# A change to a kernel

A Trainium2 kernel in Tile. Each change is traced through the code before it is run; then its result is given, and at the end why.

## The inputs

The reference program's inputs, by name, type and shape:

~~~text
x: float32 [4, 512, 512]
ctx_512: float32 [4, 512, 128]
g_xattn: float32 [2]
g_ffn: float32 [2]
L0_xattn_Wq: float32 [128, 128]
L0_xattn_Wk: float32 [128, 128]
L0_xattn_gamma_raw: float32 []
L0_ffn_router_w: float32 [512, 8]
L0_ffn_w_gate: float32 [8, 512, 256]
L0_ffn_w_up: float32 [8, 512, 256]
L0_ffn_w_down: float32 [8, 256, 512]
L0_ffn_sw_gate: float32 [512, 512]
L0_ffn_sw_up: float32 [512, 512]
L0_ffn_sw_down: float32 [512, 512]
L1_xattn_W_k: float32 [128, 128]
L1_xattn_b_k: float32 [128]
L1_xattn_ln_gamma: float32 [512]
L1_xattn_ln_beta: float32 [512]
L1_ffn_ln1_w: float32 [512]
L1_ffn_ln2_w: float32 [512]
L1_ffn_Wq: float32 [512, 512]
L1_ffn_Wk: float32 [512, 512]
L1_ffn_Wv: float32 [512, 512]
L1_ffn_Wo: float32 [512, 512]
L1_ffn_A: float32 [512, 16]
L1_ffn_B: float32 [16, 2048]
L1_ffn_W_in_base: float32 [2048, 512]
L1_ffn_W_up_base: float32 [2048, 512]
L1_ffn_W_down: float32 [512, 2048]
~~~

## The kernel

This version passes the check below. Parts that the changes do not touch are left out, as marked.

~~~python
from contextlib import ExitStack
import concourse.bass as bass
import concourse.tile as tile
from concourse import mybir
from concourse.masks import make_identity
from concourse._compat import with_exitstack
F32 = mybir.dt.float32
FR = mybir.dt.float32r
BF16 = mybir.dt.bfloat16
I32 = mybir.dt.int32
AF = mybir.ActivationFunctionType
ALU = mybir.AluOpType
AX = mybir.AxisListType
PSUM = bass.MemoryType.PSUM
DRAM = bass.MemoryType.DRAM
DVE = mybir.EngineType.DVE
FMAX = 3.4028234663852886e38
BIG = 3.0e38
BELOW = -(2.0**118)
NB = 4
S = 512
D = 512
C = 128
TT = S // 128
DC = D // 128
NT = NB * TT
E = 8
HE = 256
CAP = 576
LATE = 4
SOON = 256
FAR = 1.0e6
TOPK = int(512 * 0.3)
FF = 2048
NCH = FF // 128
G = 2
R = 16
NH = 16
HD = 32
SIM0 = 1.0 / (32.0**0.5 * 4.0)
SIM1 = 512.0**-0.5
QSCALE = 1.0 / HD**0.5
MID = TOPK - 4.5
GAINS = (1.0, 0.7, 0.45, 0.35)
SH_NOW = (4, 2, 2, 2)
SPLITS = (0, 0, 0, 8)
SPLITS_B = 2
EARLY = 5
PX = PN = PR = 0
ZN_V = True
XWP = (2, 1, 1, 1)
LOW_P = 0
PUTS = (2, 2, 2, 2)
WARM = 9
HOLD = ('weights', 'keys', 'stats', 'mask', 'search')
PW = 0
HLO = ()
VPV = False
YA = False
NP = (0, 0, 0, 0)
PRE = True
HSG = ()
PLAN = [
# ... lines 64 to 111 left out
def flamingo_kernel(ctx: ExitStack, tc: tile.TileContext, t: dict, out: bass.AP):
    nc = tc.nc
    def pool(stack, name, space=None, side=None):
        kw = {"space": space} if space is not None else {}
        return stack.enter_context(tc.tile_pool(name=name, bufs=1, side=side, reuse_waits="tile", **kw))
    const = pool(ctx, "const")
    small = pool(ctx, "small")
    dram = pool(ctx, "dram", DRAM)
    ppool = pool(ctx, "ppool")
    def page(k, name, dt=F32):
        return ppool.tile([128, DC, S], dt, tag=f"P{k}", name=name)
    def f32(ap):
        return ap.bitcast(F32)
    def split(raw, hi, lo, eng, eng2=None):
        if eng is nc.gpsimd:
            eng.tensor_scalar(hi, raw, 1.0, 0.0, ALU.mult, ALU.add)
        elif eng is nc.scalar:
            eng.copy(hi, raw)
        else:
            eng.tensor_copy(hi, raw)
        return (eng2 or eng).tensor_tensor(lo, raw, f32(hi), ALU.subtract)
    def mm3(ps, lhs, rhs, n, start=True, stop=True):
        i, last = 0, 3 * n - 1
        for k in range(n):
            (lh, ll), (rh, rl) = lhs(k), rhs(k)
            for a, b in ((lh, rh), (lh, rl), (ll, rh)):
                nc.tensor.matmul(ps, lhsT=a, rhs=b, start=start and i == 0, stop=stop and i == last)
                i += 1
    wq0 = const.tile([128, 2, C], F32, name="wq0")
    nc.sync.dma_start(wq0[:, 0], t["l0_wqT"])
    nc.scalar.dma_start(wq0[:, 1], t["l0_wkT"])
    sc = const.tile([128, 5], F32, name="sc")
# ... lines 144 to 146 left out
    ln1w = const.tile([128, DC], F32, name="ln1w")
    ln2w = const.tile([128, DC], F32, name="ln2w")
# ... lines 149 to 152 left out
    ident = const.tile([128, 128], F32, name="ident")
    make_identity(nc, ident)
    ones_b = const.tile([128, 128], BF16, name="ones_b")
    nc.gpsimd.memset(ones_b, 1.0)
    tri_b = const.tile([128, 128], BF16, name="tri_b")
# ... lines 158 to 160 left out
        pattern=[[1, 128]], channel_multiplier=-1,
    )
    iota8 = const.tile([128, 8], F32, name="iota8")
    for j in range(8):
        nc.gpsimd.memset(iota8[:, j : j + 1], float(j))
    mhalf = const.tile([128, 2 * TT], F32, name="mhalf")
    nc.gpsimd.memset(mhalf, -0.5)
    th = const.tile([128, 4], F32, name="th")
    nc.scalar.activation(th, sc[:, 0:4], AF.Tanh)
    gm = const.tile([128, 1], F32, name="gm")
# ... lines 171 to 173 left out
    ca = const.tile([128, 1], F32, name="ca")
    nc.vector.tensor_scalar(ca, gm, -1.0, 1.0, ALU.mult, ALU.add)
    nc.vector.tensor_tensor(ca, ca, g_x0, ALU.mult)
    gh, ghm = (const.tile([128, 1], F32, name=n) for n in ("gh", "ghm"))
    nc.vector.tensor_scalar(gh, g_f0, 0.5, None, ALU.mult)
    nc.vector.tensor_scalar(ghm, g_f0, -0.5, None, ALU.mult)
    cb = const.tile([128, 1], F32, name="cb")
    nc.vector.scalar_tensor_tensor(cb, gm, 0.25, g_x0, ALU.mult, ALU.mult)
    def row_stats(b, name):
        mv = small.tile([128, TT, 2], F32, tag="mv", bufs=2, name=f"mv_{name}")
        for i in range(TT):
            st = small.tile([128, 6], F32, tag="st", bufs=4, name=f"st_{name}_{i}")
            nc.vector.bn_stats(st, x[b][:, i, :])
            nc.vector.bn_aggr(mv[:, i, :], st)
        return mv
    def rsqrt(v, name, steps=3):
        n = v.shape[1]
        r = small.tile([128, n], F32, tag=f"rs{n}", bufs=4, name=f"rs_{name}")
        u = small.tile([128, n], F32, tag=f"rq_u{n}", bufs=2, name=f"rq_u_{name}")
        half = small.tile([128, n], I32, tag=f"rq_h{n}", bufs=2, name=f"rq_h_{name}")
        nc.vector.tensor_scalar(half, v.bitcast(I32), 1, None, ALU.logical_shift_right)
        nc.vector.tensor_scalar(r.bitcast(I32), half, -1.0, 1597463007.0, ALU.mult, ALU.add)
        for _ in range(steps):
            nc.vector.tensor_tensor(u, r, r, ALU.mult)
            nc.vector.scalar_tensor_tensor(u, u, -0.5, v, ALU.mult, ALU.mult)
            nc.vector.scalar_tensor_tensor(r, u, 1.5, r, ALU.add, ALU.mult)
        return r
    def rstd(mv, terms, name):
        n = len(terms)
        v = small.tile([128, 2 * TT], F32, tag="rp_v", bufs=2, name=f"rp_v_{name}")[:, 0 : n * TT]
        for k, (a, b) in enumerate(terms):
            nc.gpsimd.tensor_scalar(v[:, k * TT : (k + 1) * TT], mv[:, :, 1], a, b, ALU.mult, ALU.add)
        r = small.tile([128, 2 * TT], F32, tag="rp_r", bufs=2, name=f"rp_r_{name}")[:, 0 : n * TT]
        nc.gpsimd.tensor_tensor(r, v, mhalf[:, 0 : n * TT], ALU.pow)
        return r
    def minus_mean(mv, r, name):
        o = small.tile([128, TT], F32, tag="off", bufs=4, name=f"off_{name}")
        nc.gpsimd.tensor_tensor(o, mv[:, :, 0], r, ALU.mult)
        nc.gpsimd.tensor_scalar(o, o, -1.0, 0.0, ALU.mult, ALU.add)
        return o
    zg = dram.tile([E * CAP, D], F32, name="zg")
    yg = dram.tile([E * CAP, D], F32, name="yg")
    zd = dram.tile([NB * S, D], F32, name="zd")
    fb = dram.tile([NB * S, D], F32, name="fb")
    wqk = dram.tile([2, 2, 128, DC, D], F32, name="wqk")
    awd = dram.tile([2, 128, DC, 272], F32, name="awd")
    qk_d = dram.tile([NB, 4, 2, 2, 128, S], F32, name="qk_d")
    mT_d = dram.tile([NB, 64, S], F32, name="mT_d")
    wff = dram.tile([NCH, 128, 2, 3, 512], F32, name="wff")
    b_d = dram.tile([64, FF], F32, name="b_d")
    kv_d = dram.tile([NB, 128, 2, S], F32, name="kv_d")
    hr_d = dram.tile([NB, 2, 128, DC, S], F32, name="hr_d")
    xr_d = dram.tile([NB, 128, TT, D], F32, name="xr_d")
    rows_g = const.tile([128, NB, TT, 2], I32, name="rows_g")
    w2 = const.tile([128, NB, TT, 2], F32, name="w2")
    beyond_w = const.tile([128, NB, TT, E], F32, name="beyond_w")
    seen = const.tile([128, E], BF16, name="seen")
    nc.gpsimd.memset(seen, 0.0)
    past = const.tile([128, 1], F32, name="past")
    nc.gpsimd.memset(past, 0.0)
    def load_ff(n, k, raw):
        if k < 2:
            nc.sync.dma_start(raw, t[("W_inT", "W_upT")[k]][:, :, n * 128 : (n + 1) * 128])
            for c in range(DC):
                nc.scalar.mul(raw[:, c], raw[:, c], ln2w[:, c : c + 1])
        else:
            nc.sync.dma_start(raw.rearrange("p c n -> p (c n)"), t["W_dnT"][:, n])
        return raw.rearrange("p c n -> p (c n)")
    def split_ff(n, k, pl, stage, tag, bufs):
        raw = load_ff(n, k, stage(f"wff_{n}_{k}", [128, DC, 128]))
        hl = pl.tile([128, 2, 512], FR, tag=tag, bufs=bufs, name=f"wffs_{n}_{k}")
        split(raw, hl[:, 0], hl[:, 1], nc.gpsimd)
        nc.sync.dma_start(wff[n, :, :, k], f32(hl))
    later = [(split_ff, n, k) for n in range(EARLY) for k in range(3)]
    def halve(n, pl, stage, tag="whl", bufs=2):
        for f, *args in later[:n]:
            f(*args, pl, stage, tag, bufs)
        del later[:n]
    sw_ = ExitStack()
    if True:
        pw = pool(sw_, "pw")
        def wpage(name, shape, dt=FR):
            return pw.tile(shape, dt, tag="W", bufs=12, name=name)
        def stage(name, shape):
            return pw.tile(shape, F32, tag="wr", bufs=3, name=name)
# ... lines 259 to 261 left out
        def ps_tile(name, tag="ps"):
            return psa.tile([128, 512], F32, tag=tag, bufs=2, name=name)
        far = pa.tile([128, S], BF16, tag="junka", name="far")
        nc.vector.memset(far, 0.0)
        bad32 = pa.tile([128, 32], F32, name="bad32")
        nc.vector.memset(bad32, 0.0)
        ctx_of, of_batch, so_of, mark = {}, {}, {}, {}
        def load_ctx0(b):
            ctx_of[b] = pa.tile([128, S], F32, tag="ctxT", bufs=2, name=f"ctxT_{b}")
            nc.sync.dma_start(ctx_of[b], t["ctxT"][b])
        load_ctx0(0)
        load_ctx0(1)
        warm = psa.tile([128, 512], F32, tag="gu", bufs=2, name="warm")
        for _ in range(WARM):
# ... lines 276 to 278 left out
        wk1T = pa.tile([128, C], F32, name="wk1T")
        nc.sync.dma_start(wk1T, t["l1_wkT"])
        bk_col = pa.tile([128, 1], F32, name="bk_col")
        nc.sync.dma_start(bk_col, t["b_k"].rearrange("(d o) -> d o", o=1))
        bk_row = pa.tile([128, C], F32, name="bk_row")
        nc.sync.dma_start(bk_row, t["b_k"].partition_broadcast(128))
        rw = pa.tile([128, DC, E], F32, name="rw")
        nc.sync.dma_start(rw, t["router_w"])
        rw2 = [pa.tile([128, DC, 72], FR, name=f"rw2_{h}") for h in range(2)]
# ... lines 288 to 292 left out
        def prepare_weights():
            wo = [wpage(f"wo_{c}", [128, 2, D], F32) for c in range(2)]
            wv = [wpage(f"wv_{c}", [128, 2, D], F32) for c in range(2)]
            a_raw = pa.tile([128, DC, R], F32, name="a_raw")
# ... lines 297 to 301 left out
            bd = pa.tile([128, 4, 4, R], F32, name="bd")
            nc.gpsimd.memset(bd, 0.0)
            a2 = pa.tile([128, DC, R], F32, name="a2")
            nc.gpsimd.tensor_tensor(a2, a_raw, ln2w.unsqueeze(2).to_broadcast([128, DC, R]), ALU.mult)
            ps = psa.tile([128, 512], F32, tag="gu", bufs=2, name="woa")
# ... lines 307 to 316 left out
            for c in range(DC):
                ps = psa.tile([128, 512], F32, tag="gu", bufs=2, name=f"wva_{c}")
# ... lines 319 to 323 left out
                af = pa.tile([128, S], F32, tag="sg", bufs=2, name=f"af_{c}")
                nc.scalar.mul(af[:, 0:256], ps[:, 0:256], ln1w[:, c : c + 1])
                nc.gpsimd.tensor_scalar(af[:, 256:272], a2[:, c, :], 1.0, 0.0, ALU.mult, ALU.add)
                ah = pa.tile([128, 2, D], FR, tag="h", bufs=4, name=f"ah_{c}")[:, :, 0:272]
# ... lines 328 to 330 left out
            b_raw = pa.tile([128, FF // 8], F32, name="b_raw")
            nc.sync.dma_start(b_raw, t["B"].rearrange("r (q n) -> (r q) n", q=8))
            b_hl = pa.tile([128, 2, S], FR, tag="h", bufs=4, name="b_hl")[:, :, 0 : FF // 8]
# ... lines 334 to 353 left out
        def search(bs, nv, bn=False):
            T = len(bs) * TT
            key = "_".join(map(str, bs))
            def sm(tag, dt=F32, shape=(), bufs=1):
                return small.tile([128, 2 * TT, *shape], dt, tag=tag, bufs=bufs, name=f"{tag}_{key}")[:, 0:T]
# ... lines 359 to 362 left out
            for n, b in enumerate(bs):
                qk = []
                cT = ctx_of[b]
                for w in range(2):
                    ps = ps_tile(f"x0qk_{b}_{w}", "sr")
                    nc.tensor.matmul(ps, lhsT=wq0[:, w], rhs=cT, start=True, stop=True)
                    sb = pa.tile([128, S], F32, tag=f"x0{w}T", name=f"x0{w}T_{b}")
                    nc.scalar.copy(sb, ps)
                    qk.append(sb)
                raw = pa.tile([128, TT, S], F32, tag="raw", bufs=2, name=f"raw_{b}")
                raws.append(raw)
                for i in range(TT):
# ... lines 375 to 379 left out
                    if bn:
                        nc.scalar.copy(raw[:, i, :], ps)
                        st = small.tile([128, 6], F32, tag="st", bufs=4, name=f"st_s_{b}_{i}")
                        nc.vector.bn_stats(st, ps)
                        nc.vector.bn_aggr(mv[:, k, :], st)
                    else:
                        nc.scalar.activation(raw[:, i, :], ps, AF.Identity, accum_out=s1[:, k : k + 1])
                        junk = pa.tile([128, S], BF16, tag="junka", name=f"jq_{b}_{i}")
# ... lines 388 to 402 left out
            def score(k):
                return raws[k // TT][:, k % TT, :]
            for n, gain in enumerate(GAINS):
                for k in range(T):
                    if k < nv:
                        junk = pa.tile([128, S], BF16, tag="junkv", bufs=2, name=f"jv_{key}_{n}_{k}")
# ... lines 409 to 412 left out
                    else:
                        junk = pa.tile([128, S], BF16, tag="junka", name=f"ja_{key}_{n}_{k}")
# ... lines 415 to 430 left out
            for k in range(T):
                sign = pa.tile([128, S], BF16, tag="junkv", bufs=2, name=f"sign_{key}_{k}")
# ... lines 433 to 435 left out
                low = pa.tile([128, S], F32, tag="low", bufs=2, name=f"low_{key}_{k}")
# ... lines 437 to 448 left out
            badT = small.tile([32, 128], F32, tag="s_bT", name=f"s_bT_{key}")
            for p in range(0, 128, 32):
                nc.vector.transpose(badT[:, p : p + 32], bad32[p : p + 32])
            flag_i = small.tile([32, 1], I32, tag="s_fi", name=f"s_fi_{key}")
# ... lines 453 to 465 left out
        def search_all(score, thr, T, flag_i, key):
# ... lines 467 to 470 left out
            with tc.If(go > 0):
                m8 = small.tile([128, 8], F32, tag="f_m8", name=f"f_m8_{key}")
                low = pa.tile([128, S], F32, tag="low", bufs=2, name=f"f_low_{key}")
# ... lines 474 to 484 left out
        def stats0(bs, act=False):
            n = len(bs) * TT
            key = "_".join(map(str, bs))
            def sm(tag, shape=()):
                return small.tile([128, 2 * TT, *shape], F32, tag=tag, bufs=2, name=f"{tag}_{key}")[:, 0:n]
            mv = sm("mv0", (2,))
            v = sm("v0")
            if act:
                s1, s2, nm = sm("s0_1"), sm("s0_2"), sm("s0_n")
                for k in range(n):
                    junk = pa.tile([128, S], BF16, tag="junka", name=f"jx_{key}_{k}")
                    nc.scalar.activation(junk, x[bs[k // TT]][:, k % TT, :], AF.Identity, accum_out=s1[:, k : k + 1])
                nc.vector.tensor_scalar(nm, s1, -1.0 / D, None, ALU.mult)
                for k in range(n):
                    junk = pa.tile([128, S], BF16, tag="junka", name=f"jy_{key}_{k}")
# ... lines 500 to 503 left out
            else:
                for k in range(n):
                    st = small.tile([128, 6], F32, tag="st", bufs=4, name=f"st_x0_{key}_{k}")
# ... lines 507 to 510 left out
            so = small.tile([128, 2, 2 * TT], F32, tag="so", bufs=3, name=f"so_{key}")[:, :, 0:n]
# ... lines 512 to 519 left out
        def scale0(b):
            so = so_of.pop(b)
            for i in range(TT):
                nc.gpsimd.tensor_scalar(
                    x[b][:, i, :], x[b][:, i, :], so[:, 0, i : i + 1], so[:, 1, i : i + 1], ALU.mult, ALU.add
                )
        def masked(b):
            raw, thr = of_batch.pop(b)
            work = pa.tile([128, TT, S], F32, tag="work", bufs=2, name=f"work_{b}")
            for i in range(TT):
                nc.scalar.activation(work[:, i, :], raw[:, i, :], AF.Tanh, scale=SIM0 / 2)
                nc.gpsimd.tensor_scalar(work[:, i, :], work[:, i, :], cb, cb, ALU.mult, ALU.add)
                nc.vector.scalar_tensor_tensor(
                    work[:, i, :], raw[:, i, :], thr[:, i : i + 1], work[:, i, :], ALU.is_ge, ALU.mult
                )
            return work
        def xattn0(b, work):
            for i in range(TT):
                (nc.vector if i >= XWP[b] else nc.gpsimd).tensor_tensor(x[b][:, i, :], x[b][:, i, :], work[:, i, :], ALU.add)
                pt = ps_tile(f"at_{b}_{i}")
                for j in range(TT):
                    nc.tensor.transpose(
                        pt[:, j * 128 : (j + 1) * 128], work[:, j, i * 128 : (i + 1) * 128], ident
                    )
                nc.vector.tensor_tensor(x[b][:, i, :], pt, x[b][:, i, :], ALU.add)
        def normalised(b, work):
# ... lines 546 to 548 left out
            else:
                v = small.tile([128, TT], F32, tag="rq_v", bufs=2, name=f"rq_v_f0_{b}")
# ... lines 551 to 554 left out
            else:
                zT = (page(6, f"zTh_{b}", FR), pa.tile([128, DC, S], FR, tag="zTl", name=f"zTl_{b}"))
# ... lines 557 to 573 left out
        def router(b, zT, zn):
# ... lines 575 to 581 left out
            def sm(shape, tag, dt=F32, bufs=1):
                return pa.tile(shape, dt, tag=tag, bufs=bufs, name=f"{tag}_{b}")
            lgT = pa.tile([128, S], F32, tag="low", bufs=2, name=f"r_lgT_{b}")
# ... lines 585 to 647 left out
            for i in range(TT):
                for k in range(2):
                    waiting.append((zn[i], rows_s[:, i, k : k + 1]))
        def put(n):
            for src, at in waiting[:n]:
                p = nc.gpsimd.indirect_dma_start(
                    out=zg[:], out_offset=bass.IndirectOffsetOnAxis(ap=at, axis=0),
                    in_=src, in_offset=None, bounds_check=E * CAP - 1, oob_is_err=False,
                ).ins
                if puts:
                    tc.declare_no_dep(p, group="puts", reason="no two tokens share a row")
                tc.add_to_no_dep_group("puts", p)
                puts.append(p)
            del waiting[:n]
        def keys(b):
            cT = ctx_of.pop(b)
            ps = psa.tile([128, 512], F32, tag="acc", bufs=2, name=f"kvT_{b}")
            nc.tensor.matmul(ps, lhsT=wk1T, rhs=cT, start=True, stop=True)
            both = pa.tile([128, 2, S], F32, tag="h", bufs=4, name=f"kvs_{b}")
            nc.scalar.activation(both[:, 0], ps, AF.Identity, bias=bk_col)
            ps = psa.tile([128, 512], F32, tag="acc", bufs=2, name=f"kv_{b}")
# ... lines 669 to 678 left out
        def shared(b, zT):
            hs = []
            for n in range(4):
                cols = slice(n * 128, (n + 1) * 128)
                ps2 = []
                for w in ("sw_gate", "sw_up"):
                    ps = psa.tile([128, 512], F32, tag="gu", bufs=2, name=f"{w}_{b}_{n}")
# ... lines 686 to 690 left out
                sg = pa.tile([128, S], F32, tag="sg", bufs=2, name=f"sg0_{b}_{n}")
                nc.scalar.activation(sg, ps2[0], AF.Silu)
                nc.vector.tensor_tensor(sg, sg, ps2[1], ALU.mult)
                h = pa.tile([128, 2, S], FR, tag="h", bufs=4, name=f"h0_{b}_{n}")
# ... lines 695 to 700 left out
            for i in range(TT):
                tok = slice(i * 128, (i + 1) * 128)
                acc = psa.tile([128, 512], F32, tag="acc", bufs=2, name=f"acc0_{b}_{i}")
# ... lines 704 to 706 left out
        work, zT, zn, units = {}, {}, {}, {}
        def do(step):
            what, b, *n = step
            if what in HOLD and 0 in mark:
                with ExitStack() as held:
                    if what in HSG and "sg" in mark:
                        held.enter_context(tc.issue_after(mark["sg"]))
                    if what == "stats" and "zT" in mark:
                        held.enter_context(tc.issue_after(mark["zT"]))
                    for ins in mark[0].values():
                        held.enter_context(tc.issue_after(ins))
                    return do_(step)
            return do_(step)
# ... lines 720 to 757 left out
        for step in PLAN:
            if step[0] == "if":
                search_all(*st)
            else:
                st = do(step) or st
        put(len(waiting))
        sa.close()
        def expert_weights(e, eng, eng2):
            w = {}
            for n in ("w_gate", "w_up", "w_down"):
                raw = stage(f"{n}_{e}", [128, 1024])
                nc.sync.dma_start(raw, t[n][:, e].rearrange("p c n -> p (c n)"))
                hi, lo = wpage(f"{n}h_{e}", [128, 1024]), wpage(f"{n}l_{e}", [128, 1024])
                split(raw, hi, lo, eng, eng2)
                w[n] = (hi, lo)
            return w
        MORE = max(SOON, CAP - SOON)
        def expert_rows(e, r0, r1):
            rows = r1 - r0
            zT = pb.tile([128, 2, DC, MORE], FR, tag="zT", bufs=2, name=f"zgT_{e}_{r0}")
            for i in range(0, rows, 128):
                n = min(128, rows - i)
                z = pb.tile([128, D], F32, tag="z", bufs=3, name=f"zr_{e}_{r0}_{i}")
# ... lines 781 to 788 left out
        def expert(e, w, r0, r1, zT):
            rows = r1 - r0
            hs = []
            for j in range(2):
                h = pb.tile([128, 2, MORE], FR, tag="h", bufs=4, name=f"he_{e}_{r0}_{j}")
# ... lines 794 to 796 left out
                    def cut(c):
                        o = c * HE + j * 128
                        return w[n][0][:, o : o + 128], w[n][1][:, o : o + 128]
                    mm3(ps[:, :rows], cut, lambda c: (zT[:, 0, c, :rows], zT[:, 1, c, :rows]), DC)
                    ps2.append(ps)
                sg = pb.tile([128, MORE], F32, tag="sg", bufs=2, name=f"sge_{e}_{r0}_{j}")[:, :rows]
# ... lines 803 to 806 left out
            for i in range(0, rows, 128):
# ... lines 808 to 814 left out
                y = pb.tile([128, D], F32, tag="y", bufs=3, name=f"y_{e}_{r0}_{i}")
# ... lines 816 to 821 left out
        def beyond():
            past_b = small.tile([128, 1], BF16, name="past_b")
# ... lines 824 to 826 left out
            past_i = small.tile([128, 1], I32, name="past_i")
# ... lines 828 to 832 left out
            with tc.If(go > 0):
                with tc.For_i(0, NT) as it:
                    z = pb.tile([128, D], F32, tag="z", bufs=3, name="fz")
# ... lines 836 to 839 left out
                    zT = pb.tile([128, 512], F32, tag="z", bufs=3, name="fzT")
                    nc.vector.tensor_copy(zT, pt)
                    wv = small.tile([128, E], F32, name="fwv")
                    nc.vector.tensor_copy(wv, w_flat[:, bass.ds(it * E, E)])
                    sumy = pb.tile([128, D], F32, tag="y", bufs=3, name="fsum")
                    nc.vector.memset(sumy, 0.0)
                    for e in range(E):
# ... lines 847 to 850 left out
                        hs = pb.tile([128, MORE], F32, tag="sg", bufs=2, name=f"fh_{e}")
# ... lines 852 to 872 left out
                for b in range(NB):
                    for i in range(TT):
                        y = pb.tile([128, D], F32, tag="z", bufs=3, name=f"fa_{b}_{i}")
# ... lines 876 to 879 left out
        sp = ExitStack()
        psb = pool(sp, "psb", PSUM)
        shares = {"pt": 2, "gu": 4, "acc": 2}
        def bank_e(name, tag):
            return psb.tile([128, 512], F32, tag=tag, bufs=shares[tag], name=name)
# ... lines 885 to 889 left out
        last = list(reversed(range(E - LATE, E)))
# ... lines 891 to 913 left out
    def bank(name, tag="big", bufs=2):
        return ps1.tile([128, 512], F32, tag=tag, bufs=bufs, name=name)
    def way(b, name):
        return bank_e(name, "way") if b == 0 else bank(name, "way", 1)
    lng = px.tile([128, S], F32, name="lng")
    nc.sync.dma_start(lng, t["ln_gamma"].partition_broadcast(128))
    lnb = px.tile([128, S], F32, name="lnb")
    nc.sync.dma_start(lnb, t["ln_beta"].partition_broadcast(128))
    def combine(b):
        early = [page(k, f"yr_0_{k}") for k in (6, 5)] if b == 0 else None
        for i in range(TT):
            for k in range(2):
                if b == 0:
                    y = early[i // 2][:, (2 * i + k) % 4]
                else:
                    y = px.tile([128, D], F32, tag="zn", bufs=3, name=f"yr_{b}_{i}_{k}")
# ... lines 930 to 937 left out
    def xattn1(b):
        kvs = px.tile([128, 2, S], F32, tag="kv", name=f"kvr_{b}")
# ... lines 940 to 945 left out
        mv2 = small.tile([128, TT, 2], F32, tag="mv2", name=f"mv2_{b}")
        sims = []
        take = TT if b < 2 else 1
        for i in range(TT):
            z = px.tile([128, D], F32, tag="zn", bufs=3, name=f"x1n_{b}_{i}")
# ... lines 951 to 957 left out
            if at == 0:
                pT = page((4, 6)[b], f"pT_{b}") if take > 1 else px.tile([128, DC, 128], F32, tag="pT", name=f"pT_{b}_{i}")
# ... lines 960 to 967 left out
            oT = px.tile([128, S], F32, tag="oT", name=f"oTs_{b}_{i}")[:, 0 : take * 128]
            nc.scalar.copy(oT, ps[:, 0 : take * 128])
            for q in range(take):
# ... lines 971 to 973 left out
                sn = px.tile([128, S], F32, tag="sn", bufs=4, name=f"sn_{b}_{k}")
                nc.scalar.copy(sn, sp)
                sims.append(sn)
                st = small.tile([128, 6], F32, tag="st", bufs=4, name=f"st2_{b}_{k}")
# ... lines 978 to 982 left out
        nm = small.tile([128, TT], F32, tag="nm1", name=f"nm1_{b}")
        se = small.tile([128, TT], F32, tag="se1", name=f"se1_{b}")
        for i in range(TT):
# ... lines 986 to 998 left out
            cf = small.tile([128, 1], F32, tag="cf", bufs=2, name=f"cf_{b}_{i}")
# ... lines 1000 to 1006 left out
    def prepare(b):
# ... lines 1008 to 1013 left out
        for i in range(TT):
            z = px.tile([128, D], F32, tag="zn", bufs=3, name=f"f1n_{b}_{i}")
# ... lines 1016 to 1025 left out
            else:
                hi, lo = (
                    px.tile([128, DC, 128], FR, tag=f"hrt{h}", bufs=1, name=f"hrt{h}_{b}_{i}") for h in range(2)
# ... lines 1029 to 1035 left out
        gs = small.tile([128, TT], F32, tag="gs", name=f"gs_{b}")
# ... lines 1037 to 1043 left out
        nc.sync.dma_start(xr_d[b], x[b])
    def first(b):
        combine(b)
        yield
        yield from xattn1(b)
        yield from prepare(b)
    for _ in first(0):
# ... lines 1051 to 1061 left out
    s1 = ExitStack()
    p1 = pool(s1, "p1")
    ps1 = pool(s1, "ps1", PSUM)
    mask = p1.tile([128, S], F32, name="mask")
    nc.gpsimd.memset(mask, 0.0)
    nc.gpsimd.affine_select(
        out=mask[:, S - 128 :], in_=mask[:, S - 128 :], compare_op=ALU.is_ge, fill=-BIG, base=0,
        pattern=[[-1, 128]], channel_multiplier=1,
    )
    VS = 416
    vp = p1.tile([128, 3 * VS + 512], FR, name="vp")
    (nc.vector if VPV else nc.gpsimd).memset(f32(vp), 0.0)
    va = {}
    sums = {}
    def value(b):
        va[b] = p1.tile([128, TT, 272], F32, tag="va", bufs=2, name=f"va_{b}")
        aw = []
        for h in range(2):
            aw.append(p1.tile([128, DC, 272], FR, tag="wqk", bufs=2, name=f"aw_{b}_{h}"))
            nc.sync.dma_start(f32(aw[h]), awd[h])
        for i in range(TT):
            tok = slice(i * 128, (i + 1) * 128)
            ps = bank(f"va_{b}_{i}")
            mm3(
                ps[:, :272], lambda c: (hr[b][0][:, c, tok], hr[b][1][:, c, tok]),
                lambda c: (aw[0][:, c, :], aw[1][:, c, :]), DC,
            )
            nc.scalar.copy(va[b][:, i, :], ps[:, :272])
    def project(b, g):
        cols = slice(g * 128, (g + 1) * 128)
        dst = qk_d[b, g]
        for k in range(2):
            w = p1.tile([128, DC, 272], FR, tag="wqk", bufs=2, name=f"wqk_{b}_{g}_{k}")
            w = w.rearrange("p c n -> p (c n)")[:, : 2 * D].rearrange("p (h c n) -> p h c n", h=2, c=DC)
            if b == 0:
                raw = whole[:, (2 * g + k) % 4].rearrange("p (c n) -> p c n", c=DC)
                nc.sync.dma_start(raw, t[("WqT", "WkT")[k]][:, :, cols])
                for c in range(DC):
                    nc.gpsimd.tensor_scalar(
                        raw[:, c], raw[:, c], ln1w[:, c : c + 1], QSCALE if k == 0 else 1.0, ALU.mult, ALU.mult
                    )
                split(raw, w[:, 0], w[:, 1], nc.gpsimd)
                for h in range(2):
                    nc.sync.dma_start(wqk[k, h, :, :, cols], f32(w[:, h]))
            else:
                for h in range(2):
                    nc.sync.dma_start(f32(w[:, h]), wqk[k, h, :, :, cols])
            ps = bank(f"qk_{b}_{g}_{k}")
            mm3(
                ps, lambda c: (w[:, 0, c, :], w[:, 1, c, :]),
                lambda c: (hr[b][0][:, c, :], hr[b][1][:, c, :]), DC,
            )
            hl = p1.tile([128, 2, S], FR, tag="hl", bufs=2, name=f"hl_{b}_{g}_{k}")
            nc.scalar.copy(hl[:, 0], ps)
            nc.vector.tensor_tensor(hl[:, 1], ps, f32(hl[:, 0]), ALU.subtract)
            nc.sync.dma_start(dst[k].rearrange("h p s -> p h s"), f32(hl))
        stacks = {}
        for half in range(2):
            for k in range(2):
                stk = p1.tile([128, 2, S], FR, tag="stk", bufs=5, name=f"stk_{b}_{g}_{half}_{k}")
                order = (0, 0, 1, 1) if k == 0 else (0, 1, 0, 1)
                for j in range(4):
                    nc.sync.dma_start(
                        f32(stk[32 * j : 32 * j + 32]),
                        dst[k, order[j], half * 64 : half * 64 + 64].rearrange("(h d) s -> d h s", d=HD),
                    )
                stacks[half, k] = stk
        return stacks
    def heads(b, g, stacks):
        for i in range(TT):
            pad = vp[:, i * VS : i * VS + 512].rearrange("p (h w) -> p h w", w=128)
            v = va[b][:, i, g * 64 : (g + 1) * 64].rearrange("p (h r) -> p h r", r=R)
            nc.gpsimd.tensor_scalar(pad[:, :, 0:R], v, 1.0, 0.0, ALU.mult, ALU.add)
            nc.gpsimd.tensor_tensor(pad[:, :, R : 2 * R], v, f32(pad[:, :, 0:R]), ALU.subtract)
        se = small.tile([128, TT, 4], F32, tag="se", bufs=2, name=f"se_{b}_{g}")
        nm = small.tile([128, TT, 4], F32, tag="nm", bufs=2, name=f"nm_{b}_{g}")
        ob = bank(f"ob_{b}_{g}", "ob", 1)
        def scores(h):
            qs, ks = stacks[h // 2, 0][:, h % 2], stacks[h // 2, 1][:, h % 2]
            prob = []
            for q in range(TT):
                n_k = (q + 1) * 128
                sp = bank(f"s_{b}_{g}_{h}_{q}", "sc", 2)
                nc.tensor.matmul(
                    sp[:, :n_k], lhsT=qs[:, q * 128 : (q + 1) * 128], rhs=ks[:, :n_k], start=True, stop=True
                )
                p = p1.tile([128, n_k], F32, tag=f"p{q}", bufs=2, name=f"p_{b}_{g}_{h}_{q}")
                nc.vector.tensor_tensor_reduce(
                    p, sp[:, :n_k], mask[:, S - n_k :], -1.0, BIG, ALU.add, ALU.min, nm[:, q, h : h + 1]
                )
                nc.scalar.activation(
                    p, p, AF.Exp, bias=nm[:, q, h : h + 1], scale=-1.0, accum_out=se[:, q, h : h + 1]
                )
                prob.append(p)
            return prob
        def values(h, prob):
            for ksel in ((0,), (2,), (1, 3)):
                tp = bank(f"tp_{b}_{g}_{h}_{ksel[0]}", "tp", 2)
                o, at = 0, {}
                for k in ksel:
                    at[k] = o
                    for q in range(k, TT):
                        nc.tensor.transpose(tp[:, o : o + 128], prob[q][:, k * 128 : (k + 1) * 128], ident)
                        o += 128
                hl = p1.tile([128, 2, S], FR, tag="pT", bufs=2, name=f"pT_{b}_{g}_{h}_{ksel[0]}")
                nc.scalar.copy(hl[:, 0, :o], tp[:, :o])
                nc.vector.tensor_tensor(hl[:, 1, :o], tp[:, :o], f32(hl[:, 0, :o]), ALU.subtract)
                for k in ksel:
                    n_q = S - k * 128
                    for a in range(2):
                        nc.tensor.matmul(
                            ob[:, k * 128 :], lhsT=vp[:, k * VS + h * 96 : k * VS + h * 96 + 128],
                            rhs=hl[:, a, at[k] : at[k] + n_q],
                            start=(h == 0 and k == 0 and a == 0), stop=(h == 3 and k == 3 and a == 1),
                        )
        for h in range(4):
            values(h, scores(h))
            yield
        os = p1.tile([128, S], F32, tag="p3", bufs=2, name=f"os_{b}_{g}")
        nc.scalar.copy(os, ob)
        tp = bank(f"ot_{b}_{g}", "tp", 2)
        for q in range(TT):
            nc.tensor.transpose(tp[:, q * 128 : (q + 1) * 128], os[:, q * 128 : (q + 1) * 128], ident)
        ri = small.tile([128, TT, 4], F32, tag="ri", name=f"ri_{b}_{g}")
        nc.vector.reciprocal(ri, se)
        on = p1.tile([128, TT * 4, 32], F32, tag="p3", bufs=2, name=f"on_{b}_{g}")
        nc.vector.tensor_tensor(
            on, tp.rearrange("p (a w) -> p a w", w=32),
            ri.rearrange("p q h -> p (q h)").unsqueeze(2).to_broadcast([128, TT * 4, 32]), ALU.mult,
        )
        if g == 0:
            sums[b] = small.tile([128, TT, R], F32, tag="sums", bufs=2, name=f"sums_{b}")
            dst = sums[b]
        else:
            dst = small.tile([128, TT, R], F32, tag="part", name=f"part_{b}_{g}")
        nc.vector.tensor_reduce(dst, on.rearrange("p (q h) (a r) -> p q r (h a)", q=TT, r=R), AX.X, ALU.add)
        if g > 0:
            nc.vector.tensor_tensor(sums[b], sums[b], dst, ALU.add)
    def modulation(b):
        md = small.tile([128, TT, R], F32, tag="md", name=f"md_{b}")
        nc.scalar.activation(md, sums[b], AF.Tanh)
        nc.vector.scalar_tensor_tensor(md, md, 0.1, va[b][:, :, 256:272], ALU.mult, ALU.mult)
        m4 = p1.tile([128, TT, 4, R], FR, tag="p1", bufs=2, name=f"m4_{b}")
        for j in range(2):
            nc.vector.tensor_copy(m4[:, :, j, :], md)
            nc.vector.tensor_tensor(m4[:, :, 2 + j, :], md, f32(m4[:, :, 0, :]), ALU.subtract)
        tp = bank(f"mt_{b}", "tp", 2)
        for q in range(TT):
            nc.tensor.transpose(
                tp[:64, q * 128 : (q + 1) * 128], f32(m4[:, q].rearrange("p j r -> p (j r)")), ident
            )
        mT = p1.tile([64, S], F32, tag="p3", bufs=2, name=f"mTs_{b}")
        nc.vector.tensor_copy(mT, tp[:64, :])
        nc.sync.dma_start(mT_d[b], mT)
    units = [(b, g) for b in range(NB) for g in range(4)]
    ahead = {}
    def attention(b):
        for g in range(4):
            n = b * 4 + g
            if g == 3 and b + 1 < NB:
                value(b + 1)
            if n + 1 < len(units):
                ahead[n + 1] = project(*units[n + 1])
            yield from heads(b, g, ahead.pop(n))
        modulation(b)
    out_r = out.rearrange("b (t p) d -> b p t d", p=128)
    def ffn(b, xf, pl, banks, rings):
        gu_bank, acc_bank = banks
        mT = pl.tile([64, S], FR, tag="mTf", name=f"mT_{b}")
        nc.sync.dma_start(f32(mT), mT_d[b])
        nc.sync.dma_start(xf, xr_d[b])
        hs = []
        for at, n in enumerate([*range(EARLY, NCH), *range(EARLY)] if b == 0 else range(NCH)):
            j = at % G
            w = pl.tile([128, 2, 2, 512], FR, tag="wgu", bufs=rings[0], name=f"wgu_{b}_{n}")
            wd = pl.tile([128, 2, 512], FR, tag="wdn", bufs=rings[1], name=f"wdn_{b}_{n}")
            if b == 0 and n >= EARLY:
                for k, hl in enumerate((w[:, :, 0], w[:, :, 1], wd)):
                    raw = load_ff(n, k, whole[:, (n * 3 + k) % 4].rearrange("p (c n) -> p c n", c=DC))
                    split(raw, hl[:, 0], hl[:, 1], nc.gpsimd)
                    nc.sync.dma_start(wff[n, :, :, k], f32(hl))
            else:
                nc.sync.dma_start(f32(w), wff[n, :, :, 0:2])
                nc.sync.dma_start(f32(wd), wff[n, :, :, 2])
            bs = pl.tile([64, 128], FR, tag="bst", bufs=2, name=f"bst_{b}_{n}")
            nc.sync.dma_start(f32(bs), b_d[:, n * 128 : (n + 1) * 128])
            pss = []
            for k in range(2):
                ps = gu_bank(f"gu_{b}_{n}_{k}")
                mm3(
                    ps, lambda c: (w[:, 0, k, c * 128 : (c + 1) * 128], w[:, 1, k, c * 128 : (c + 1) * 128]),
                    lambda c: (hr[b][0][:, c, :], hr[b][1][:, c, :]), DC, stop=(k == 1),
                )
                if k == 0:
                    nc.tensor.matmul(ps, lhsT=bs, rhs=mT, start=False, stop=True)
                pss.append(ps)
            sg = pl.tile([128, S], F32, tag="sg", bufs=1, name=f"sg1_{b}_{n}")
            nc.scalar.activation(sg, pss[0], AF.Silu)
            nc.vector.tensor_tensor(sg, sg, pss[1], ALU.mult)
            h = pl.tile([128, 2, S], FR, tag="h", bufs=rings[2], name=f"h1_{b}_{n}")
            split(sg, h[:, 0], h[:, 1], nc.scalar, nc.gpsimd)
            hs.append((h, wd))
            if j == G - 1:
                for i in range(TT):
                    tok = slice(i * 128, (i + 1) * 128)
                    acc = acc_bank(f"acc1_{b}_{n}_{i}")
                    mm3(
                        acc, lambda m: (hs[m][0][:, 0, tok], hs[m][0][:, 1, tok]),
                        lambda m: (hs[m][1][:, 0], hs[m][1][:, 1]), G,
                    )
                    nc.vector.scalar_tensor_tensor(xf[:, i, :], acc, g_f1, xf[:, i, :], ALU.mult, ALU.add)
                    if at == NCH - 1:
                        nc.sync.dma_start(out_r[b, :, i, :], xf[:, i, :])
                hs = []
            yield
    nc.sync.dma_start(xr_d[3], x[3])
    whole = page(3, "whole")
    value(0)
    ahead[0] = project(0, 0)
    rest = first(1)
    for _ in attention(0):
        next(rest, None)
    for _ in rest:
# ... lines 1285 to 1296 left out
        for _ in attention(b):
# ... lines 1298 to 1302 left out
        for _ in ff:
# ... lines 1304 to 1309 left out
    p3 = pool(s3, "p3", side="right")
    ps3 = pool(s3, "ps3", PSUM)
    for _ in ffn(
        3, page(0, "xf_3"), p3,
        (lambda n: ps3.tile([128, 512], F32, tag="gu", bufs=5, name=n),
         lambda n: ps3.tile([128, 512], F32, tag="acc", bufs=3, name=n)), (4, 5, 4),
# ... lines 1316 to 1321 left out
    def rows(w):
        return w.reshape(w.shape[0] // 128, 128, -1).transpose(1, 0, 2)
    def experts(w):
        return w.reshape(w.shape[0], w.shape[1] // 128, 128, -1).transpose(2, 0, 1, 3)
# ... lines 1326 to 1357 left out
def kernel(**inputs):
# ... lines 1359 to 1363 left out
    for name, a in _laid_out(inputs).items():
        arrays[f"in_{name}"] = a
        t[name] = nc.dram_tensor(f"in_{name}", a.shape, mybir.dt.from_np(a.dtype), kind="ExternalInput").ap()
    out = nc.dram_tensor("out_0", (NB, S, D), mybir.dt.from_np(np.dtype("float32")), kind="ExternalOutput").ap()
# ... lines 1368 to 1372 left out
~~~

## The check

Each version is built for the chip and then run in the instruction-level simulator with its race detector on. The run must end, and the outputs must be finite and agree with the reference within bounds. A version can fail by a data race, a semaphore race, a deadlock, NaN or inf, wrong values, a read of memory that it has not written, or a refusal by the build. The simulator fills memory that was never written with NaN and refuses most reads of bytes that still belong to an earlier tile. Tile gives a tile its slot at its first write; tiles of one tag take their slots in the order in which the code first writes them, while other ready work may be reordered; a deadlock over slots is found when the kernel is built.

## Change 1, to the kernel above

~~~diff
--- before.py
+++ after.py
@@ -57,6 +57,8 @@
 HLO = ()
 VPV = False
 YA = False
+STK = 5
+PB = 2
 NP = (0, 0, 0, 0)
 PRE = True
 HSG = ()
@@ -222,6 +224,7 @@
     wff = dram.tile([NCH, 128, 2, 3, 512], F32, name="wff")
     b_d = dram.tile([64, FF], F32, name="b_d")
     kv_d = dram.tile([NB, 128, 2, S], F32, name="kv_d")
+    one_d = dram.tile([2, 2 * S], F32, name="one_d")
     hr_d = dram.tile([NB, 2, 128, DC, S], F32, name="hr_d")
     xr_d = dram.tile([NB, 128, TT, D], F32, name="xr_d")
     rows_g = const.tile([128, NB, TT, 2], I32, name="rows_g")
@@ -1062,15 +1065,27 @@
     s1 = ExitStack()
     p1 = pool(s1, "p1")
     ps1 = pool(s1, "ps1", PSUM)
-    mask = p1.tile([128, S], F32, name="mask")
+    mask = p1.tile([128, S], BF16, name="mask")
     nc.gpsimd.memset(mask, 0.0)
     nc.gpsimd.affine_select(
         out=mask[:, S - 128 :], in_=mask[:, S - 128 :], compare_op=ALU.is_ge, fill=-BIG, base=0,
         pattern=[[-1, 128]], channel_multiplier=1,
     )
-    VS = 416
-    vp = p1.tile([128, 3 * VS + 512], FR, name="vp")
-    (nc.vector if VPV else nc.gpsimd).memset(f32(vp), 0.0)
+    maskT = p1.tile([128, 128], F32, name="maskT")
+    nc.gpsimd.memset(maskT, BIG)
+    nc.gpsimd.affine_select(
+        out=maskT, in_=maskT, compare_op=ALU.is_ge, fill=-BIG, base=0, pattern=[[1, 128]], channel_multiplier=-1,
+    )
+    VW = 2 * R + 1
+    vp = p1.tile([128, TT, 2, 3 * VW], FR, name="vp")
+    nc.gpsimd.memset(f32(vp), 0.0)
+    for h in range(2):
+        o = h * 2 * VW + 2 * R
+        nc.gpsimd.memset(f32(vp[:, :, :, o : o + 1]), 1.0)
+    one_s = p1.tile([2, 2 * S], F32, tag="os", bufs=2, name="one_s")
+    nc.gpsimd.memset(one_s, 1.0)
+    nc.sync.dma_start(one_d, one_s)
+    MR, HI = nc.scalar.copy, nc.scalar.copy
     va = {}
     sums = {}
     def value(b):
@@ -1118,90 +1133,115 @@
         stacks = {}
         for half in range(2):
             for k in range(2):
-                stk = p1.tile([128, 2, S], FR, tag="stk", bufs=5, name=f"stk_{b}_{g}_{half}_{k}")
-                order = (0, 0, 1, 1) if k == 0 else (0, 1, 0, 1)
-                for j in range(4):
+                stk = p1.tile([128, 2, S], FR, tag="stk", bufs=STK, name=f"stk_{b}_{g}_{half}_{k}")
+                order = (0, 0, 1) if k == 0 else (0, 1, 0)
+                for j in range(3):
                     nc.sync.dma_start(
                         f32(stk[32 * j : 32 * j + 32]),
                         dst[k, order[j], half * 64 : half * 64 + 64].rearrange("(h d) s -> d h s", d=HD),
                     )
+                if k == 1:
+                    nc.sync.dma_start(f32(stk[96:98]).rearrange("x h s -> x (h s)"), one_d)
                 stacks[half, k] = stk
         return stacks
-    def heads(b, g, stacks):
+    def maxima(b, g, half, stacks):
+        key = f"{b}_{g}_{half}"
+        qs, ks = stacks[half, 0], stacks[half, 1]
+        nm = small.tile([128, 2, TT], F32, tag="nm", bufs=2, name=f"nm_{key}")
+        for h in range(2):
+            for q in range(TT):
+                n_k = (q + 1) * 128
+                sp = bank(f"s_{key}_{h}_{q}", "sc", 2)
+                nc.tensor.matmul(
+                    sp[:, :n_k], lhsT=qs[0:96, h, q * 128 : (q + 1) * 128], rhs=ks[0:96, h, :n_k], start=True, stop=True
+                )
+                junk = p1.tile([128, S], BF16, tag="junk", bufs=1, name=f"js_{key}_{h}_{q}")
+                nc.vector.tensor_tensor_reduce(
+                    junk[:, :n_k], sp[:, :n_k], mask[:, S - n_k :], -1.0, BIG, ALU.add, ALU.min, nm[:, h, q : q + 1]
+                )
+        hm = small.tile([128, 2, 2 * TT], FR, tag="hm", bufs=2, name=f"hm_{key}")
+        flat = nm.rearrange("p h q -> p (h q)")
+        nc.vector.tensor_copy(hm[:, 0], flat)
+        nc.vector.tensor_tensor(hm[:, 1], flat, f32(hm[:, 0]), ALU.subtract)
+        tp = bank(f"mx_{key}", "tp", 2)
+        nc.tensor.transpose(tp[0 : 4 * TT, 0:128], f32(hm).rearrange("p x n -> p (x n)"), ident)
+        mr = small.tile([4 * TT, 128], F32, tag="mr", bufs=2, name=f"mr_{key}")
+        MR(mr, tp[0 : 4 * TT, 0:128])
+        nc.sync.dma_start(f32(qs[96:98]).rearrange("x h (q n) -> x h q n", q=TT), mr)
+    def weighted(b, g, half, stacks):
+        key = f"{b}_{g}_{half}"
+        qs, ks = stacks[half, 0], stacks[half, 1]
         for i in range(TT):
-            pad = vp[:, i * VS : i * VS + 512].rearrange("p (h w) -> p h w", w=128)
-            v = va[b][:, i, g * 64 : (g + 1) * 64].rearrange("p (h r) -> p h r", r=R)
+            v = va[b][:, i, g * 64 + half * 32 : g * 64 + half * 32 + 32].rearrange("p (h r) -> p h r", r=R)
+            pad = vp[:, i, half].rearrange("p (h w) -> p h w", w=VW)[:, 0:3:2]
             nc.gpsimd.tensor_scalar(pad[:, :, 0:R], v, 1.0, 0.0, ALU.mult, ALU.add)
             nc.gpsimd.tensor_tensor(pad[:, :, R : 2 * R], v, f32(pad[:, :, 0:R]), ALU.subtract)
-        se = small.tile([128, TT, 4], F32, tag="se", bufs=2, name=f"se_{b}_{g}")
-        nm = small.tile([128, TT, 4], F32, tag="nm", bufs=2, name=f"nm_{b}_{g}")
-        ob = bank(f"ob_{b}_{g}", "ob", 1)
-        def scores(h):
-            qs, ks = stacks[h // 2, 0][:, h % 2], stacks[h // 2, 1][:, h % 2]
-            prob = []
-            for q in range(TT):
-                n_k = (q + 1) * 128
-                sp = bank(f"s_{b}_{g}_{h}_{q}", "sc", 2)
+        ob = bank(f"ob_{key}", "ob", 1)[0 : 2 * VW]
+        def part(blocks, first, last):
+            h0, k0 = blocks[0]
+            sp = bank(f"t_{key}_{h0}_{k0}", "tp", 2)
+            o, at = 0, []
+            for h, k in blocks:
+                n_q = S - k * 128
                 nc.tensor.matmul(
-                    sp[:, :n_k], lhsT=qs[:, q * 128 : (q + 1) * 128], rhs=ks[:, :n_k], start=True, stop=True
-                )
-                p = p1.tile([128, n_k], F32, tag=f"p{q}", bufs=2, name=f"p_{b}_{g}_{h}_{q}")
-                nc.vector.tensor_tensor_reduce(
-                    p, sp[:, :n_k], mask[:, S - n_k :], -1.0, BIG, ALU.add, ALU.min, nm[:, q, h : h + 1]
-                )
-                nc.scalar.activation(
-                    p, p, AF.Exp, bias=nm[:, q, h : h + 1], scale=-1.0, accum_out=se[:, q, h : h + 1]
-                )
-                prob.append(p)
-            return prob
-        def values(h, prob):
-            for ksel in ((0,), (2,), (1, 3)):
-                tp = bank(f"tp_{b}_{g}_{h}_{ksel[0]}", "tp", 2)
-                o, at = 0, {}
-                for k in ksel:
-                    at[k] = o
-                    for q in range(k, TT):
-                        nc.tensor.transpose(tp[:, o : o + 128], prob[q][:, k * 128 : (k + 1) * 128], ident)
-                        o += 128
-                hl = p1.tile([128, 2, S], FR, tag="pT", bufs=2, name=f"pT_{b}_{g}_{h}_{ksel[0]}")
-                nc.scalar.copy(hl[:, 0, :o], tp[:, :o])
-                nc.vector.tensor_tensor(hl[:, 1, :o], tp[:, :o], f32(hl[:, 0, :o]), ALU.subtract)
-                for k in ksel:
-                    n_q = S - k * 128
-                    for a in range(2):
-                        nc.tensor.matmul(
-                            ob[:, k * 128 :], lhsT=vp[:, k * VS + h * 96 : k * VS + h * 96 + 128],
-                            rhs=hl[:, a, at[k] : at[k] + n_q],
-                            start=(h == 0 and k == 0 and a == 0), stop=(h == 3 and k == 3 and a == 1),
-                        )
-        for h in range(4):
-            values(h, scores(h))
-            yield
-        os = p1.tile([128, S], F32, tag="p3", bufs=2, name=f"os_{b}_{g}")
+                    sp[:, o : o + n_q], lhsT=ks[0:98, h, k * 128 : (k + 1) * 128], rhs=qs[0:98, h, k * 128 :],
+                    start=True, stop=True,
+                )
+                at.append(o)
+                o += n_q
+            n_b = len(at)
+            if n_b == 1:
+                nc.vector.tensor_tensor(sp[:, 0:128], sp[:, 0:128], maskT, ALU.min)
+            else:
+                d = sp.rearrange("p (n w) -> p n w", w=128)[:, 0 : at[1] // 128 + 1 : at[1] // 128]
+                nc.vector.tensor_tensor(d, d, maskT.unsqueeze(1).to_broadcast([128, 2, 128]), ALU.min)
+            p = p1.tile([128, S], F32, tag="p", bufs=PB, name=f"p_{key}_{h0}_{k0}")
+            nc.scalar.activation(p, sp, AF.Exp)
+            hl = p1.tile([128, 2, S], FR, tag="pT", bufs=2, name=f"pT_{key}_{h0}_{k0}")
+            HI(hl[:, 0], p)
+            nc.vector.tensor_tensor(hl[:, 1], p, f32(hl[:, 0]), ALU.subtract)
+            for (h, k), a in zip(blocks, at):
+                n_q = S - k * 128
+                for x in range(2):
+                    nc.tensor.matmul(
+                        ob[:, k * 128 :], lhsT=vp[:, k, half, h * VW : (h + 2) * VW],
+                        rhs=hl[:, x, a : a + n_q],
+                        start=first and (h, k) == blocks[0] and x == 0, stop=last and (h, k) == blocks[-1] and x == 1,
+                    )
+        part([(0, 0)], True, False)
+        part([(0, 1), (0, 3)], False, False)
+        yield
+        part([(1, 0)], False, False)
+        part([(1, 1), (1, 3)], False, False)
+        part([(0, 2), (1, 2)], False, True)
+        os = p1.tile([2 * VW, S], F32, tag="os", bufs=2, name=f"os_{key}")
         nc.scalar.copy(os, ob)
-        tp = bank(f"ot_{b}_{g}", "tp", 2)
+        tp = bank(f"ot_{key}", "tp", 2)
         for q in range(TT):
-            nc.tensor.transpose(tp[:, q * 128 : (q + 1) * 128], os[:, q * 128 : (q + 1) * 128], ident)
-        ri = small.tile([128, TT, 4], F32, tag="ri", name=f"ri_{b}_{g}")
-        nc.vector.reciprocal(ri, se)
-        on = p1.tile([128, TT * 4, 32], F32, tag="p3", bufs=2, name=f"on_{b}_{g}")
+            nc.tensor.transpose(
+                tp[:, q * 2 * VW : (q + 1) * 2 * VW], os[:, q * 128 : (q + 1) * 128], ident[0 : 2 * VW, 0 : 2 * VW]
+            )
+        tv = tp[:, 0 : TT * 2 * VW].rearrange("p (a w) -> p a w", w=VW)
+        ri = small.tile([128, TT * 2], F32, tag="ri", name=f"ri_{key}")
+        nc.vector.reciprocal(ri, tv[:, :, 2 * R])
+        on = p1.tile([128, TT * 2, 2 * R], F32, tag="on", name=f"on_{key}")
         nc.vector.tensor_tensor(
-            on, tp.rearrange("p (a w) -> p a w", w=32),
-            ri.rearrange("p q h -> p (q h)").unsqueeze(2).to_broadcast([128, TT * 4, 32]), ALU.mult,
+            on, tv[:, :, 0 : 2 * R], ri.unsqueeze(2).to_broadcast([128, TT * 2, 2 * R]), ALU.mult,
         )
-        if g == 0:
+        if g + half == 0:
             sums[b] = small.tile([128, TT, R], F32, tag="sums", bufs=2, name=f"sums_{b}")
             dst = sums[b]
         else:
-            dst = small.tile([128, TT, R], F32, tag="part", name=f"part_{b}_{g}")
+            dst = small.tile([128, TT, R], F32, tag="part", name=f"part_{key}")
         nc.vector.tensor_reduce(dst, on.rearrange("p (q h) (a r) -> p q r (h a)", q=TT, r=R), AX.X, ALU.add)
-        if g > 0:
+        if g + half > 0:
             nc.vector.tensor_tensor(sums[b], sums[b], dst, ALU.add)
+        yield
     def modulation(b):
         md = small.tile([128, TT, R], F32, tag="md", name=f"md_{b}")
         nc.scalar.activation(md, sums[b], AF.Tanh)
         nc.vector.scalar_tensor_tensor(md, md, 0.1, va[b][:, :, 256:272], ALU.mult, ALU.mult)
-        m4 = p1.tile([128, TT, 4, R], FR, tag="p1", bufs=2, name=f"m4_{b}")
+        m4 = p1.tile([128, TT, 4, R], FR, tag="on", name=f"m4_{b}")
         for j in range(2):
             nc.vector.tensor_copy(m4[:, :, j, :], md)
             nc.vector.tensor_tensor(m4[:, :, 2 + j, :], md, f32(m4[:, :, 0, :]), ALU.subtract)
@@ -1210,7 +1250,7 @@
             nc.tensor.transpose(
                 tp[:64, q * 128 : (q + 1) * 128], f32(m4[:, q].rearrange("p j r -> p (j r)")), ident
             )
-        mT = p1.tile([64, S], F32, tag="p3", bufs=2, name=f"mTs_{b}")
+        mT = p1.tile([64, S], F32, tag="os", bufs=2, name=f"mTs_{b}")
         nc.vector.tensor_copy(mT, tp[:64, :])
         nc.sync.dma_start(mT_d[b], mT)
     units = [(b, g) for b in range(NB) for g in range(4)]
@@ -1222,7 +1262,12 @@
                 value(b + 1)
             if n + 1 < len(units):
                 ahead[n + 1] = project(*units[n + 1])
-            yield from heads(b, g, ahead.pop(n))
+            stacks = ahead.pop(n)
+            maxima(b, g, 1, stacks)
+            yield from weighted(b, g, 0, stacks)
+            if n + 1 < len(units):
+                maxima(*units[n + 1], 0, ahead[n + 1])
+            yield from weighted(b, g, 1, stacks)
         modulation(b)
     out_r = out.rearrange("b (t p) d -> b p t d", p=128)
     def ffn(b, xf, pl, banks, rings):
@@ -1278,6 +1323,7 @@
     whole = page(3, "whole")
     value(0)
     ahead[0] = project(0, 0)
+    maxima(0, 0, 0, ahead[0])
     rest = first(1)
     for _ in attention(0):
         next(rest, None)
~~~

### Trace

1. Hunks in order.
 - Constants `STK = 5`, `PB = 2`.
 - DRAM tile `one_d` [2, 1024].
 - Setup: `mask` becomes BF16. `maskT` [128,128] is new. `vp` becomes [128, 4, 2, 99] with ones columns. `one_s` uses tag `os` and is sent to `one_d`.
 - `project`: three 32-row bands per stack instead of four, plus rows 96:98 of the k stack taken from `one_d`.
 - `heads` splits into `maxima` (banks `sc`, `tp`; tags `junk`, `nm`, `hm`, `mr`; a DMA into `qs[96:98]`) and `weighted` (banks `tp`, `ob`; tags `p`, `pT`, `os`, `on`).
 - `modulation`: tags `on` and `os` replace `p1` and `p3`.
 - `attention`, and the call before `first(1)`: new order of `maxima` and `weighted`.

2. Masks. `maskT` keeps BIG where q − k ≥ 0 (`pattern=[[1, 128]], channel_multiplier=-1`) and takes -BIG elsewhere. The new score tile has k on partitions and q along the row, so this is the causal side. `mask` in BF16 holds about -3.0e38, under BF16's maximum near 3.39e38. `junk` in BF16 receives about +3.0e38, also finite. A rounded mask only has to lose the minimum, and it does.

3. `vp`. Each (i, half) row of 99 is V0 (33), a zero block (33), V1 (33). Ones go to `o = h * 2 * VW + 2 * R`: 32 and 98. `pad` picks blocks 0 and 2 and writes columns 0:16 and 16:32, so the ones survive. The window `h * VW : (h + 2) * VW` is 0:66 for h=0 (V0, zero) and 33:99 for h=1 (zero, V1). Head h therefore lands on output rows 33h to 33h+32, and the other head's rows get zeros added.

4. Stacks. With q order (0,0,1) and k order (0,1,0), the three bands give hi·hi, hi·lo, lo·hi. The dropped lo·lo term is second order. Are rows 98:128, now unwritten, read? `maxima` uses `[0:96]` and `weighted` uses `[0:98]` on both operands, so they are not. Row writers: k rows 96:98 come from `one_d`, written by `nc.sync.dma_start(one_d, one_s)` earlier. q rows 96:98 come from the `mr` DMA.

5. `maxima`. `nm` gets min of -(score+mask), that is minus the row maximum. `hm[:, 0]` is its rounded part and `hm[:, 1]` the rest. Flattened, the 16 columns are x·8 + h·4 + q. The transpose puts them on partitions 0:16 with 128 queries along the row.
 The DMA destination `qs[96:98]` viewed x, h, q, n walks in that same sequence: source partition 0 is x0 h0 q0, partition 7 is x0 h1 q3, partition 15 is x1 h1 q3. Does a side step partitions in a later dim? The source stays [16, 128] and the destination has partitions in dim 0 only, so the Trainium skill's DMA warning about partitions stepped in later dims is not met. The two shapes differ, [16,128] against [2,2,4,128], with 2048 elements each. The Trainium skill does not say whether the builder wants equal shapes; this stays an open risk.

6. Meaning. The `weighted` score is q·k + 1·(-max hi) + 1·(-max lo), at most about zero. The same `p` feeds values and the ones column, so any rounding of the shift cancels in `ri`. The denominator is near 1 or more.

7. `part`, traced.
 - `[(0,0)]`: 512 columns, diagonal at 0:128.
 - `[(0,1),(0,3)]`: 384 + 128 = 512, `at` = [0, 384], the slice `0:4:3` picks blocks 0 and 3.
 - `[(0,2),(1,2)]`: 256 + 256, `0:3:2` picks blocks 0 and 2.
 - The h=1 parts match the h=0 ones.
 Every `sp` column is written before `nc.scalar.activation(p, sp, AF.Exp)`. The second `start=True` in the bank clears bits, not data, by the PSUM page of the Trainium skill, and nothing accumulates in `sp`. The in-place `min` has one PSUM input and a 4-byte output: legal.

8. `ob`. First matmul: h=0, k=0, x=0, start, over 66 partitions and all 512 columns, so every later accumulation finds its bits set. All (h,k) pairs appear once: 00, 01, 03, 10, 11, 13, 02, 12. The last has `stop`. `os` copies rows 0:66. Four transposes with `ident[0:66, 0:66]` fill 264 columns. `tv` is [128, 8, 33] with index q·2+h, and column 32 is the sum. The reduce's `(h a)` merge has strides 32 and 16, which combine. `g + half == 0` starts `sums[b]`; the other seven add.

9. Slots of `stk`, five. Call the four tiles of unit n A0, A1, B0, B1. Unit n+1's A0 takes the fifth slot, its A1 waits for n's A0, B0 for n's A1, B1 for n's B0, and the next unit's A0 for n's B1. n's A tiles end with `weighted(n,0)`, n's B tiles with `weighted(n,1)`.
 `maxima(n+1,0)` needs n+1's A0 and A1, hence only `weighted(n,0)`, which stands before it. `maxima(n+1,1)` needs n+1's B1, hence `weighted(n,1)`, also before it.

10. Is there a cycle through the sync queue? `weighted(n,1)` needs the `mr` DMA of (n,1), which the code writes after `project(n+1)`, whose B1 load waits for `weighted(n,1)`. In strict text order this would lock. The `mr` DMA does not depend on that load, however, and writes no tile of tag `stk` for the first time. Tile may place ready work ahead of a slot-blocked write, and it finds a slot only once the release is scheduled. The dependency graph itself is acyclic: `mr`(n,1), `weighted(n,1)`, release, B1 load.

11. `mr`, two slots: the write for (n+1,0) needs the DMA of (n,0), done before `weighted(n,0)`. The write for (n+1,1) needs that of (n,1), before `weighted(n,1)`. `on` has one slot: `on` is read by the reduce before the next write, and `m4` follows the last reduce. `os` has two: `one_s` is freed by its DMA, the others by transposes or by the `mT_d` store. PSUM tags keep their counts: `big` 2, `way` 1, `sc` 2, `tp` 2, `ob` 1, eight banks.

12. Yield counts: `weighted` yields twice and is called twice per g, four in all as before. So `first(1)` has again had 12 nexts when g = 3 calls `value(1)` and `project(1, 0)`. `maxima(1,0,0)` comes later still.

13. Space. Changed p1 tags before: mask 2048, vp 7040, p0–p3 10240, sum 19328. After: mask 1024, maskT 512, vp 3168, junk 1024, p 4096, os 8192, on 1024, sum 19040. `small` loses 320 and gains nm 64, hm 128, mr 1024, ri 32: plus 928. The net growth is 640 bytes in this phase and 928 in earlier ones. The full total cannot be formed from the printed lines.

14. Reuse of `vp`: the GpSimd refill of a half follows the previous unit's matmuls on it through tracked accesses. The `mr` DMA is on the same issuing engine as the loads that took the slot and touches only rows 96:98. The readers of those rows come after it as a tracked dependency. Vector operands all start at partition 0.

15. Weighing. No certain fault was met. The riskiest new access is the `mr` DMA into `qs[96:98]`: its order closes by the x, h, q match of step 5, and its queue position by step 10. The residual risks are a build refusal over the unequal shapes or the small pool's growth, then a slot deadlock. The forecast is a pass.

Verdict before the run: it passes the check (chance of passing: 71 in 100).

### Result

The version passed the check.

## Why change 1 passed

A near version produced NaN or inf:

~~~text
NonfiniteError: dt.float32@t_0_0_0_0_0_6457_set:[[512, 128], [1, 512]]_acted has 436 nonfinite elements, 0.665283203125%
~~~

From that version to this one:

~~~diff
--- before.py
+++ after.py
@@ -1072,4 +1072,9 @@
         pattern=[[-1, 128]], channel_multiplier=1,
     )
+    maskT = p1.tile([128, 128], F32, name="maskT")
+    nc.gpsimd.memset(maskT, BIG)
+    nc.gpsimd.affine_select(
+        out=maskT, in_=maskT, compare_op=ALU.is_ge, fill=-BIG, base=0, pattern=[[1, 128]], channel_multiplier=-1,
+    )
     VW = 2 * R + 1
     vp = p1.tile([128, TT, 2, 3 * VW], FR, name="vp")
@@ -1185,11 +1190,12 @@
                 at.append(o)
                 o += n_q
+            n_b = len(at)
+            if n_b == 1:
+                nc.vector.tensor_tensor(sp[:, 0:128], sp[:, 0:128], maskT, ALU.min)
+            else:
+                d = sp.rearrange("p (n w) -> p n w", w=128)[:, 0 : at[1] // 128 + 1 : at[1] // 128]
+                nc.vector.tensor_tensor(d, d, maskT.unsqueeze(1).to_broadcast([128, 2, 128]), ALU.min)
             p = p1.tile([128, S], F32, tag="p", bufs=PB, name=f"p_{key}_{h0}_{k0}")
             nc.scalar.activation(p, sp, AF.Exp)
-            for a in at:
-                nc.gpsimd.affine_select(
-                    out=p[:, a : a + 128], in_=p[:, a : a + 128], compare_op=ALU.is_ge, fill=0.0, base=0,
-                    pattern=[[1, 128]], channel_multiplier=-1,
-                )
             hl = p1.tile([128, 2, S], FR, tag="pT", bufs=2, name=f"pT_{key}_{h0}_{k0}")
             HI(hl[:, 0], p)
~~~

Exp could most easily have broken. `maxima` takes each query's maximum after adding `mask`, so the shift in `qs[96:98]` bounds only causal scores. `part` computes whole diagonal blocks, so entries with q < k get that shift without being bounded by it; a large excess overflows fp32 in Exp.

The passing version keeps them out with `nc.vector.tensor_tensor(sp[:, 0:128], sp[:, 0:128], maskT, ALU.min)`, or the two-block form. `maskT` is -BIG where q < k, so Exp gives 0, and BIG elsewhere, leaving causal scores alone. The min stands before `nc.scalar.activation(p, sp, AF.Exp)`.

The near version lacked both `maskT` and the min. It zeroed those entries of `p` by `affine_select` with `fill=0.0` only after Exp. The message reports 436 nonfinite elements in a [128, 512] tensor ending in `_acted`; 436 of 65536 is the stated 0.665283203125%.

The deciding rule, finite on the way as well as at the end, comes from the check and the message; the unbounded scores come from the code. Whether the late fill would have given right outputs on a chip is not run.

The trace in hindsight. The forecast was right, but the trace did not see the risk the near version met. Step 2 gives the sides of `maskT` correctly and step 7 traces the in-place min, yet only for slices and legality; neither says that Exp stays finite because of it. Step 6 is false: the score is "at most about zero" holds for causal entries only; in a diagonal block the q < k entries are unbounded until the min. Step 15 names the `mr` DMA as riskiest instead. The other counts hold on recount: 19328, 19040, 928, 640 bytes, eight banks, 12 nexts. The pass settles, for build and simulator, the unequal DMA shapes of step 5, the slot order of step 10, which leaned on Tile's freedom to reorder, and the unformed space total of step 13.

To carry over. When a softmax shift is a maximum over allowed keys only, check that disallowed scores are masked before Exp, not zeroed after it: the shift does not bound them, and this check rejects an inf on the way.
